# A change to a kernel

A Trainium2 kernel in raw Bass. Each change is traced through the code before it is run; then its result is given, and at the end why.

## The inputs

From the reference program:

~~~python
kernel_name = 'mk_recurrent_d2_jaxref_r8_09fd78'
~~~

The reference program's inputs, by name, type and shape:

~~~text
L0_attn_x: float32 [8, 256, 256]
L0_attn_Wq: float32 [256, 256]
L0_attn_Wk: float32 [256, 64]
L0_attn_Wv: float32 [256, 64]
L0_attn_Wo: float32 [256, 256]
L0_ffn_norm_w: float32 [256]
L0_ffn_gate_w: float32 [16, 256]
L0_ffn_gate_b: float32 [16]
L0_ffn_w1: float32 [16, 512, 256]
L0_ffn_b1: float32 [16, 512]
L0_ffn_w2: float32 [16, 256, 256]
L0_ffn_b2: float32 [16, 256]
L1_attn_wq: float32 [256, 256]
L1_attn_wk: float32 [256, 256]
L1_attn_wv: float32 [256, 256]
L1_attn_wo: float32 [256, 256]
L1_ffn_wq_gate: int32 [704, 256]
L1_ffn_s_gate: float32 [704]
L1_ffn_wq_up: int32 [704, 256]
L1_ffn_s_up: float32 [704]
L1_ffn_wq_down: int32 [256, 704]
L1_ffn_s_down: float32 [256]
~~~

## The kernel

This version passes the check below. Parts that the changes do not touch are left out, as marked.

~~~python
from contextlib import ExitStack
import numpy as np
import concourse.bass as bass
from concourse import mybir
ALU = mybir.AluOpType
ACT = mybir.ActivationFunctionType
AX = mybir.AxisListType
F32 = mybir.dt.float32
F32R = mybir.dt.float32r
BF16 = mybir.dt.bfloat16
I32 = mybir.dt.int32
U32 = mybir.dt.uint32
P = 128
B, T, D = 8, 256, 256
QT = T // P
KC = D // P
NT = B * QT
H0, G0, HD0 = 32, 8, 8
H1, HD1 = 16, 16
E, TOPK, I = 16, 4, 256
BLOCKS = NT * TOPK + E - 1
BPB = 12
HID = 704
HC = (HID + P - 1) // P
ROWS = [min(P, HID - c * P) for c in range(HC)]
# ... lines 26 to 30 left out
def build(nc, a, out):
    tokens = nc.dram_tensor("expert_tokens", [BLOCKS * P, 1], U32).ap()
    t_rows = nc.dram_tensor("normed_rows", [NT * P, D], F32).ap()
    y_rows = nc.dram_tensor("expert_rows", [BLOCKS * P, D], F32).ap()
    s_rows = nc.dram_tensor("attention_rows", [(NT + QT) * P, D], F32).ap()
    with ExitStack() as ctx:
        def sb(name, shape, dt=F32):
            return ctx.enter_context(nc.sbuf_tensor(name, shape, dt))
# ... lines 39 to 46 left out
        m["slots"] = sb("slots", [P, NT + QT, TOPK], U32)
        m["gates"] = sb("gates", [P, NT, TOPK])
        m["block_expert"] = sb("block_expert", [1, BLOCKS], I32)
        m["block_tokens"] = sb("block_tokens", [P, BLOCKS], U32)
        m["token_no"] = sb("token_no", [P, NT], U32)
        m["w_qkv"] = sb("w_qkv", [P, KC, D + 2 * G0 * HD0])
        m["w_o"] = sb("w_o", [P, QT, D])
# ... lines 54 to 56 left out
        m["top"] = sb("top", [P, NT, 8])
        m["chosen"] = sb("chosen", [P, NT, E])
        m["row_of"] = sb("row_of", [P, NT, E])
        m["row_list"] = sb("row_list", [P, NT, 8])
        m["last_block"] = sb("last_block", [P, E])
# ... lines 62 to 67 stand in the diff
        layer1(nc, a, m, y_rows, s_rows, out)
def sems(nc, ctx, names):
    return {n: ctx.enter_context(nc.semaphore(n)) for n in names}
class Chain:
    def __init__(self, eng, sem, base=0):
        self.eng, self.sem, self.base, self.n = eng, sem, base, 0
    def then(self, ins):
        self.n += 1
        ins.then_inc(self.sem, 1)
        return ins
    def wait(self):
        self.eng.wait_ge(self.sem, self.base + self.n)
# ... lines 80 to 85 stand in the diff
    c.link(nc.vector.tensor_scalar(y.bitcast(I32), w.bitcast(I32), -1.0, float(0x5F3759DF), ALU.mult, ALU.add))
    for _ in range(4):
        c.link(nc.vector.tensor_tensor(w, y, y, ALU.mult))
        c.link(nc.vector.scalar_tensor_tensor(out=w, in0=w, scalar=-0.5, in1=v, op0=ALU.mult, op1=ALU.mult))
        c.link(nc.vector.scalar_tensor_tensor(out=y, in0=w, scalar=1.5, in1=y, op0=ALU.add, op1=ALU.mult))
def route(nc, a, m, tokens, t_rows):
    x, mr, bank = m["x"], m["mean_rstd"], m["bank"]
    CH = 4
    with ExitStack() as ctx:
        def sb(name, shape, dt=F32):
            return ctx.enter_context(nc.sbuf_tensor(name, shape, dt))
        x_in = [ctx.enter_context(nc.semaphore(f"x_in{c}")) for c in range(NT // CH)]
        s = sems(nc, ctx, "consts_in cleared vec t_made stored_even stored_odd t_turned t_cols logit_psum "
                          "mask_bf counted attention_in "
                          "pool_set dma_zero".split())
# ... lines 101 to 122 left out
        before = sb("before", [P, P], BF16)
# ... lines 124 to 128 left out
        zeros = sb("zeros", [BLOCKS, P], U32)
        block = ctx.enter_context(nc.Block())
        xv = a["x"].rearrange("b (i p) d -> p (b i) d", p=P)
        @block.sync
        def _(sp):
            for name in ("t_made", "t_cols", "vec", "stored_even", "stored_odd"):
                sp.sem_inc(s[name], 1)
            sp.sem_inc(s["t_turned"], 1 + 1)
# ... lines 137 to 147 left out
            for dst, src in constants:
                sp.dma_start(dst, src).then_inc(s["consts_in"], 16)
            for dst, src in ((m["w_qkv"][:], a["wqkv0"].rearrange("(c p) n -> p c n", p=P)),
                             (m["w_o"][:], a["wo0"].rearrange("(c p) n -> p c n", p=P)),
                             (m["cos"][:], a["cos"]), (m["sin"][:], a["sin"])):
                sp.dma_start(dst, src).then_inc(s["attention_in"], 16)
# ... lines 154 to 166 left out
        def _(pool):
            pool.memset(zeros[:], 0).then_inc(s["pool_set"], 1)
            nc.gpsimd.memset(m["kT"][:].rearrange("p h g t -> p (h g t)").bitcast(F32), 0.0)
            nc.gpsimd.memset(m["v"][:], 0.0).then_inc(s["cleared"], 1)
            pool.wait_ge(s["cleared"], 1)
# ... lines 172 to 178 left out
        def _(pe):
# ... lines 180 to 200 left out
        def _(act):
# ... lines 202 to 209 left out
        def _(dve):
# ... lines 211 to 255 left out
            c.link(dve.tensor_copy(marks[:, :, 0:TOPK], top[:, :, 0:TOPK]))
# ... lines 257 to 263 left out
            for n in range(NT):
                c.link(dve.tensor_tensor(cum[:, n + 1, :], cum[:, n, :], tot[:, n, :], ALU.add))
            c.link(dve.tensor_tensor(cmp[:], cum[:, NT, :].unsqueeze(2).broadcast_to([P, E, NT]),
                                     multiples[:].unsqueeze(1).broadcast_to([P, E, NT]), ALU.is_gt))
            c.link(dve.tensor_reduce(need[:], cmp[:], AX.X, ALU.add))
            c.link(dve.tensor_tensor(cmp[:], need[:].unsqueeze(1).broadcast_to([P, E, E]), upto[:], ALU.mult))
            c.link(dve.tensor_reduce(end[:], cmp[:], AX.X, ALU.add))
            c.link(dve.tensor_tensor(start[:], end[:], need[:], ALU.subtract))
            c.link(dve.tensor_scalar(start[:], start[:], float(P), 1.0, ALU.mult, ALU.add))
            c.link(dve.tensor_tensor(where[:].rearrange("p n e -> p (n e)"), bank[2][:, 0:NT * E],
                                     cum[:, 0:NT, :].rearrange("p n e -> p (n e)"), ALU.add))
            c.link(dve.tensor_tensor(where[:], where[:], start[:].unsqueeze(1).broadcast_to([P, NT, E]), ALU.add))
# ... lines 276 to 279 left out
            dve.tensor_scalar(m["slots"][:, 0:NT, :], best[:, :, 0:TOPK], -1.0, None, ALU.add).then_inc(s["counted"], 2)
CONSTS = 13
def weave(attention, other, steps):
    tick, attending, beside = 0, True, True
    while attending or beside:
        if attending:
            attending = next(attention, "end") != "end"
        for _ in range(steps.get(tick, 0) if attending else 1):
            beside = beside and next(other, "end") != "end"
        tick += 1
def batches(eng, batch):
# ... lines 291 to 294 left out
    batch(B - 1, done, done // 2, BLOCKS - done)
def layer0(nc, a, m, tokens, t_rows, y_rows, s_rows):
# ... lines 297 to 305 left out
    with ExitStack() as ctx:
        def sb(name, shape, dt=F32):
            return ctx.enter_context(nc.sbuf_tensor(name, shape, dt))
        counts = ("xn_made xn_turned xn_cols qkv_psum rot v_made stacked q_turned q_cols k_turned k_cols "
                          "row_scores row_max max_turned max_rows shift_even shift_odd key_scores probs ctx_psum ctx_out "
                          "ctx_turned ctx_norm norm_steps s_psum s_made s_stored "
# ... lines 312 to 322 stand in the diff
        xn = sb("xn", [P, QT, D])
        xnT = sb("xnT", [P, KC, T])
        t1 = sb("rot_a", [P, ROT])
        t2 = sb("rot_b", [P, ROT])
        qT = sb("qT", [P, HJ, T], F32R)
        kT, v = m["kT"], m["v"]
# ... lines 329 to 331 left out
        ended = sb("ended", [1, BLOCKS, E])
        expert_no = sb("expert_no", [1, BLOCKS])
# ... lines 334 to 336 left out
        qs = shared[:, 0:2048].rearrange("p (i n) -> p i n", i=QT)
        ks = shared[:, 2048:2560].rearrange("p (i n) -> p i n", i=QT)
# ... lines 339 to 348 left out
        gate = sb("gate", [P, I])
        lin = sb("lin", [P, I])
        tanh = sb("tanh", [P, I])
        actd = sb("actd", [P, I])
        actT = sb("actT", [P, KC * P])
        y = sb("y", [P, D])
        back = sb("back", [BLOCKS, P], U32)
        back_f = sb("back_f", [BLOCKS, P])
        block = ctx.enter_context(nc.Block())
        @block.sync
        def _(sp):
            for name in counts:
                sp.sem_inc(s[name], 1)
# ... lines 362 to 365 left out
            for k in range(KC):
                sp.dma_start(w1[:, k, :], a["w1"][k * P:(k + 1) * P, :]).then_inc(s["experts_in"], 16)
            sp.wait_ge(s["parts"], 3)
            for k in range(KC):
                sp.dma_start(w2[:, k, :], a["w2"][k * P:(k + 1) * P, :]).then_inc(s["experts_in"], 16)
            def batch(b, first, pairs, blocks):
                def attention():
# ... lines 373 to 378 left out
                    for _ in range(33):
# ... lines 380 to 383 left out
                    for g in range(G0):
                        if 1 <= g < G0 - 1:
                            send_shift(g + 1)
                        for _ in range(4):
                            yield
                    for _ in range(4):
                        yield
                    sp.wait_ge(s["s_made"], 1 + b + 1)
                    sp.dma_start(s_rows.rearrange("(n p) d -> p n d", p=P)[:, bass.ds(b * QT, QT), :],
                                 s_sb[:]).then_inc(s["s_stored"], 16)
                    yield
                def experts():
                    yield
                    for k in range(blocks + 1 if blocks else 0):
# ... lines 398 to 403 left out
                        if k >= 1:
                            sp.wait_ge(s["y_made"], 1 + first + k)
                            sp.dma_start(y_rows[bass.ds((first + k - 1) * P, P), :], y[:]).then_inc(s["y_stored"], 16)
# ... lines 407 to 412 left out
            sp.wait_ge(s["y_stored"], 1 + 16 * BLOCKS)
        @block.gpsimd
        def _(pool):
            def gather(n, u):
                nc.gpsimd.tensor_copy(rows_no[:, u:u + 1], m["block_tokens"][:, bass.ds(n, 1)]).then_inc(s["picked"], 1)
                pool.wait_ge(s["picked"], 1 + 2 * n + 2)
                nc.gpsimd.tensor_tensor(carrier[:, 1:2], carrier[:, 0:1], carrier[:, 0:1], ALU.add).then_inc(s["picked"], 1)
                nc.gpsimd.indirect_dma_start(rows_in[:, u, :], None, t_rows,
                                             bass.IndirectOffsetOnAxis(rows_no[:, u:u + 1], 0)).then_inc(gathered[u], 16)
# ... lines 422 to 424 left out
            for n in range(NT):
                for k in range(TOPK):
                    pool.indirect_dma_start(tokens, bass.IndirectOffsetOnAxis(m["slots"][:, n, k:k + 1], 0),
                                            m["token_no"][:, n:n + 1], None).then_inc(s["scattered"], 16)
            pool.wait_ge(s["scattered"], 16 * NT * TOPK)
            pool.dma_start(back[:], tokens.rearrange("(n p) o -> n (p o)", p=P)).then_inc(s["tokens_back"], 16)
            pool.wait_ge(s["blocks_known"], 1)
            gather(0, 0)
            gather(1, 1)
            def batch(first, pairs, blocks, ahead):
                for k in range(blocks):
                    if k + 2 < blocks + ahead:
                        pool.wait_ge(s["rows_turned"], 1 + (first + k) + 1)
                        pool.wait_ge(gathered[k % 2], 16 * (pairs + k // 2 + 1))
                        gather(first + k + 2, k % 2)
            with pool.Fori(0, B - 2) as b:
                batch(b * BPB, b * (BPB // 2), BPB, 2)
            done = (B - 2) * BPB
# ... lines 443 to 448 stand in the diff
            def batch(b, first, pairs, blocks):
                def attention():
                    yield
                    pe.wait_ge(s["xn_made"], 1 + QT * b + QT)
# ... lines 453 to 461 left out
                    for i in range(QT):
                        for k in range(KC):
                            ins = pe.matmul(C[i][:, 0:QKV], xnT[:, k, i * P:(i + 1) * P], w_qkv[:, k, :],
# ... lines 465 to 469 left out
                    for f in range(4):
                        if f == 0:
                            pe.wait_ge(s["stacked"], 1 + 2 * b + 2)
                        for c in range(2):
                            for i in range(QT):
                                ins = pe.transpose(RING[f][:, (c * QT + i) * P:(c * QT + i + 1) * P],
                                                   qs[:, i, (2 * f + c) * P:(2 * f + c + 1) * P], m["ident"][:])
# ... lines 477 to 479 left out
                    for h in range(2):
                        for i in range(QT):
                            ins = pe.transpose(MISC[:, (h * QT + i) * P:(h * QT + i + 1) * P],
                                               ks[:, i, h * P:(h + 1) * P], m["ident"][:])
# ... lines 484 to 487 left out
                    for f in range(ROW_FILLS):
# ... lines 489 to 492 left out
                        if u == 0:
                            pe.matmul(o[:], qT[:, hj, 0:P], kT[:, hj // 4, :, 0:P], start=True, stop=False)
                            ins = pe.matmul(o[:], m["ident_bf"][:], m["row_mask"][:].unsqueeze(1).broadcast_to([P, 4, P]),
                                            start=False, stop=True)
                        else:
                            pe.matmul(o[:], qT[:, hj, P:T], kT[:, hj // 4, 2 * u - 2:2 * u, :], start=True, stop=False)
# ... lines 499 to 564 left out
                    if blocks == 0:
                        pe.wait_ge(s["tokens_f"], 1)
                        pe.transpose(TB[:, 0:BLOCKS], back_f[:], m["ident"][0:BLOCKS, 0:BLOCKS]).then_inc(s["tokens_turned"], 1)
# ... lines 568 to 619 left out
        def _(act):
            def batch(b, first, pairs, blocks):
                def attention():
# ... lines 623 to 644 left out
                    for g in range(G0):
                        for u in range(3):
# ... lines 647 to 650 left out
                            if u < 2:
                                dst = p0[:, g % 2, 2 * u:2 * u + 2, :].rearrange("p j q -> p (j q)")
                            else:
                                dst = p1[:, g % 2, :, :].rearrange("p j q -> p (j q)")
                            act.activation(dst, S[f % 2][:], ACT.Exp, scale=float(HD0) ** -0.5).then_inc(s["probs"], 1)
# ... lines 656 to 672 left out
                def experts():
# ... lines 674 to 681 left out
                    for k in range(blocks + 1 if blocks else 0):
# ... lines 683 to 697 left out
                        if k >= 1:
                            act.wait_ge(s["y_psum"], 1 + n)
                            act.wait_ge(s["y_stored"], 1 + 16 * (n - 1))
# ... lines 701 to 705 left out
        def _(dve):
            V = nc.vector
            def split_bias():
                dve.wait_ge(s["weights_in"], 16 * 4)
                b12, left, half = w2[:, 0, 0:768], w2[:, 0, 768:1536], w2[:, 0, 1536:1920].bitcast(BF16)
                V.tensor_copy(bias[:], b12).then_inc(s["parts"], 1)
                dve.wait_ge(s["parts"], 1)
# ... lines 713 to 716 left out
                V.tensor_copy(bias[32:64, :], half[32:64, :]).then_inc(s["parts"], 1)
                V.tensor_tensor(bias[64:96, :], left[64:96, :], half[64:96, :], ALU.subtract).then_inc(s["parts"], 1)
# ... lines 719 to 738 left out
            def batch(b, first, pairs, blocks):
# ... lines 740 to 766 left out
                def normalise(n):
# ... lines 768 to 771 left out
                    dst = cx[:, i, h * P:(h + 1) * P].rearrange("p (g j d) -> p j g d", g=4, j=4)
# ... lines 773 to 775 left out
                def attention():
# ... lines 777 to 794 left out
                    for g in range(2, 4):
                        r = slice(32 * g, 32 * g + 32)
                        V.tensor_copy(kT[r, :, g, :], MISC[r, :].rearrange("p (h t) -> p h t", h=2)).then_inc(s["k_cols"], 1)
                    yield
                    for f in range(ROW_FILLS):
# ... lines 800 to 804 left out
                        if u == 0:
                            dst, src = heads[:, 0, h, :, j], o[:].rearrange("p (g t) -> p g t", g=4)
                        else:
                            dst, src = heads[:, 1, h, 2 * u - 2:2 * u, j], o[:].rearrange("p (g t) -> p g t", g=2)
                        V.tensor_reduce(dst, src, AX.X, ALU.max, negate=True).then_inc(s["row_max"], 1)
# ... lines 810 to 831 left out
                    if first_batch:
                        dve.wait_ge(s["tokens_back"], 16)
                        V.tensor_copy(back_f[:], back[:]).then_inc(s["tokens_f"], 1)
                        dve.wait_ge(s["tokens_turned"], 1)
                        V.tensor_copy(m["block_tokens"][:], TB[:, 0:BLOCKS]).then_inc(s["blocks_known"], 1)
                    yield
                def experts():
                    yield
                    for k in range(blocks + 1 if blocks else 0):
                        n = first + k
                        if k < blocks:
                            dve.wait_ge(s["hidden"], 1 + n + 1)
                            dve.wait_ge(s["acted"], 1 + n)
                            V.tensor_scalar(gate[:], HB[:, 0:I], LIMIT, None, ALU.min).then_inc(s["gate_in"], 1)
                            V.tensor_scalar(lin[:], HB[:, I:2 * I], LIMIT, -LIMIT, ALU.min, ALU.max).then_inc(s["lin_in"], 1)
                            dve.wait_ge(s["lin_in"], 1 + n + 1)
                            V.tensor_scalar(lin[:], lin[:], 1.0, 0.5, ALU.add, ALU.mult).then_inc(s["lin_scaled"], 1)
# ... lines 849 to 851 left out
                        if k < blocks:
                            dve.wait_ge(s["tanh_done"], 1 + n + 1)
                            dve.wait_ge(s["act_turned"], 1 + n)
                            V.scalar_tensor_tensor(out=actd[:], in0=tanh[:], scalar=1.0, in1=gate[:],
                                                   op0=ALU.add, op1=ALU.mult).then_inc(s["mid"], 1)
# ... lines 857 to 863 left out
                assert c.n == STEPS, c.n
            batches(dve, batch)
def beside(attention, head, at):
    for tick, _ in enumerate(attention):
        if tick in at:
            next(head, None)
        yield
    assert next(head, None) is None
def layer1(nc, a, m, y_rows, s_rows, out):
# ... lines 873 to 879 left out
    CHOICES = QT * TOPK
    with ExitStack() as ctx:
        def sb(name, shape, dt=F32):
            return ctx.enter_context(nc.sbuf_tensor(name, shape, dt))
        counts = ("s_in picked1 head_steps steps1 f_made f_tanh x_made xn_made1 xn_turned1 xn_cols1 qk_psum v_psum "
                          "v_cols high_parts stacked1 q_turned1 q_cols1 k_turned1 k_low k_high row_scores1 row_max1 max_turned1 "
# ... lines 886 to 908 stand in the diff
        carrier = sb("carrier", [P, 2])
        ready = sb("ready", [P, 2])
# ... lines 911 to 918 stand in the diff
        nmax = sb("nmax1", [P, QT, H1])
        nmaxT = sb("nmaxT1", [H1, 3 * P], F32R)
        p0 = sb("p0_1", [P, 2, 4, T])
        p1 = sb("p1_1", [P, 2, 4, P])
        ctx_sb = sb("ctx_sb1", [P, 2, T])
# ... lines 924 to 930 left out
        down = sb("down", [P, QT, D])
        dtanh = sb("dtanh", [P, QT, D])
        dout = sb("dout", [P, QT, D])
        block = ctx.enter_context(nc.Block())
        @block.sync
        def _(sp):
            for name in counts:
                sp.sem_inc(s[name], 1)
# ... lines 939 to 952 stand in the diff
            rd = raw[:].rearrange("p c n -> p (c n)")
            for c in range(HC - 1):
                sp.dma_start(rd[:, c * D:(c + 1) * D], a["w_down"][c * P:(c + 1) * P, :]).then_inc(s["ffn_in"], 16)
            sp.wait_ge(s["cast"], 3)
            sp.dma_start(rd[0:ROWS[-1], 0:D], a["w_down"][(HC - 1) * P:, :]).then_inc(s["ffn_in"], 16)
            def next_rows(b):
                sp.wait_ge(s["x_made"], 1 + QT * b + QT)
                sp.dma_start(s0[:], sv[:, bass.ds(b * QT + QT, QT), :]).then_inc(s["s_in"], 16)
            def batch(b, last):
                def attention():
# ... lines 963 to 968 left out
                    for _ in range(26):
# ... lines 970 to 973 left out
                    for g in range(GROUPS):
                        if 1 <= g < GROUPS - 1:
                            send_shift(g + 1)
                        for _ in range(4):
                            yield
                    for _ in range(4):
# ... lines 980 to 984 left out
                    sp.dma_start(ov[:, bass.ds(b * QT, QT), :], dout[:]).then_inc(s["stored"], 16)
                    yield
                for _ in attention():
# ... lines 988 to 993 left out
            sp.wait_ge(s["s_in"], 1 + 16 * (B + 1))
        @block.gpsimd
        def _(pool):
            pool.memset(ready[:], 0.0).then_inc(s["picked1"], 1)
            pool.wait_ge(s["picked1"], 1 + 1)
# ... lines 999 to 1021 stand in the diff
                pool.wait_ge(s["f_made"], 1 + QT * b)
# ... lines 1023 to 1029 stand in the diff
                    yield
                    yield
                    pe.wait_ge(s["xn_made1"], 1 + QT * b + QT)
                    pe.wait_ge(s["s_made1"], 1 + b)
                    for k in range(KC):
# ... lines 1035 to 1041 left out
                    for i in range(QT):
                        for k in range(KC):
                            ins = pe.matmul(C[i][:], xnT[:, k, i * P:(i + 1) * P], w_qkv[:, k, 0:2 * D],
                                            start=(k == 0), stop=(k == KC - 1))
                        ins.then_inc(s["qk_psum"], 1)
                    for i in range(QT):
                        for k in range(KC):
                            ins = pe.matmul(MISC[:, i * D:(i + 1) * D], xnT[:, k, i * P:(i + 1) * P], w_qkv[:, k, 2 * D:],
# ... lines 1050 to 1055 left out
                    for f_ in range(8):
                        src = qs if f_ < 4 else ks
# ... lines 1058 to 1061 left out
                        for c in range(2):
                            for i in range(QT):
                                j = 2 * (f_ % 4) + c
                                ins = pe.transpose(RING[f_ % 4][:, (c * QT + i) * P:(c * QT + i + 1) * P],
                                                   src[:, i, j * P:(j + 1) * P], m["ident"][:])
# ... lines 1067 to 1070 left out
                    for f_ in range(ROW_FILLS):
# ... lines 1072 to 1074 left out
                        if f_ < GROUPS:
                            for c in range(2):
                                j = 2 * f_ + c
                                pe.matmul(o[:, c * T:(c + 1) * T], qT[:, j, 0:P], kT[:, j, :, 0:P], start=True, stop=False)
                                ins = pe.matmul(o[:, c * T:(c + 1) * T], m["ident_bf"][:],
                                                m["row_mask"][:].unsqueeze(1).broadcast_to([P, 2, P]), start=False, stop=True)
                        else:
                            j = f_ - GROUPS
                            pe.matmul(o[:], qT[:, j, P:T], kT[:, j, :, :], start=True, stop=False)
# ... lines 1084 to 1159 left out
                def feed_forward():
                    for c in range(HC + 2):
                        if c < HC:
                            r = ROWS[c]
                            if c == 0:
                                pe.wait_ge(s["xn_cols1"], 1 + b + 1)
                                pe.wait_ge(s["cast"], 4)
                            pe.wait_ge(s["hid_made"], 1 + HC * b + max(c - 1, 0))
# ... lines 1168 to 1172 left out
                        if c >= 2:
                            d_ = c - 2
                            r = ROWS[d_]
                            pe.wait_ge(s["hid_made"], 1 + HC * b + d_ + 1)
# ... lines 1177 to 1189 left out
        def _(act):
            def head(b):
                yield
                for i in range(QT):
                    act.wait_ge(s["f_made"], 1 + QT * b + i + 1)
                    act.activation(ft[:, i, :], f[:, i, :], ACT.Tanh, scale=0.5).then_inc(s["f_tanh"], 1)
                yield
            def batch(b, last):
                def attention():
# ... lines 1199 to 1210 left out
                    parts = "p (n r c d) -> p n r c d"
# ... lines 1212 to 1223 left out
                    for f_ in range(4):
                        act.wait_ge(s["k_turned1"], 1 + 4 * b + f_ + 1)
                        act.activation(kT[0:64, 2 * f_:2 * f_ + 2, 0, :], RING[f_ % 4][0:64, :].rearrange("p (c t) -> p c t", c=2),
                                       ACT.Copy).then_inc(s["k_low"], 1)
                        yield
                    for _ in range(ROW_FILLS + 1):
# ... lines 1230 to 1234 left out
                    for g in range(GROUPS):
                        for u in range(3):
# ... lines 1237 to 1240 left out
                            dst = (p0[:, g % 2, 2 * u:2 * u + 2, :] if u < 2 else p1[:, g % 2, :, :])
                            act.activation(dst.rearrange("p j q -> p (j q)"), S[f_ % 2][:], ACT.Exp,
                                           scale=float(HD1) ** -0.5).then_inc(s["probs1"], 1)
# ... lines 1244 to 1261 left out
                def feed_forward():
                    for c in range(HC):
                        r = ROWS[c]
                        if c == 0:
                            act.wait_ge(s["scales"], 4)
                        act.wait_ge(s["hid_psum"], 1 + HC * b + c + 1)
                        act.wait_ge(s["hid_mid"], 1 + HC * b + max(c - 1, 0))
# ... lines 1269 to 1273 left out
                weave(attention() if last else beside(attention(), head(b + 1), HEAD_AT), feed_forward(), FFN_AT)
            for _ in head(0):
                pass
            with act.Fori(0, B - 1) as b:
                batch(b, False)
            batch(B - 1, True)
# ... lines 1280 to 1296 stand in the diff
                                           ALU.subtract, ALU.mult))
                for k in range(TOPK):
                    c.wait()
                    for i in range(QT):
                        ins = V.scalar_tensor_tensor(out=f[:, i, :], in0=rows[:, i * TOPK + k, :],
                                                     scalar=m["gates"][:, bass.ds(b * QT + i, 1), k], in1=f[:, i, :],
                                                     op0=ALU.mult, op1=ALU.add)
                        if k < TOPK - 1:
                            c.then(ins)
# ... lines 1306 to 1311 stand in the diff
                                                  op0=ALU.add, op1=ALU.mult))
                c.wait()
                for i in range(QT):
                    c.then(V.scalar_tensor_tensor(out=ft[:, i, :], in0=ft[:, i, :], scalar=0.5, in1=s0[:, i, :],
                                                  op0=ALU.mult, op1=ALU.mult))
                c.wait()
                for i in range(QT):
                    V.tensor_tensor(xs[i], xs[i], ft[:, i, :], ALU.add).then_inc(s["x_made"], 1)
# ... lines 1320 to 1329 left out
                c.link(V.tensor_scalar(ve[:], mv[:, 1, :], EPS, None, ALU.add))
# ... lines 1331 to 1336 left out
                assert c.n == HEAD, c.n
            def batch(b, last):
                c = Chain(dve, s["steps1"], 1 + b * STEPS)
                xs = [x[:, bass.ds(b * QT + i, 1), :].rearrange("p o d -> p (o d)") for i in range(QT)]
                def normalise(g):
                    dve.wait_ge(s["ctx_turned1"], 1 + GROUPS * b + g + 1)
                    o = MISC[:, 0:T].rearrange("p (i j r) -> p i j r", i=QT, j=4)
                    c.link(V.reciprocal(rec[:], o[:, :, :, HD1]))
                    V.tensor_tensor(cx[:, :, 64 * g:64 * g + 64].rearrange("p i (j d) -> p i j d", j=4), o[:, :, :, 0:HD1],
                                    rec[:].unsqueeze(3).broadcast_to([P, QT, 4, HD1]), ALU.mult).then_inc(s["ctx_norm1"], 1)
                def attention():
                    for _ in range(4):
                        yield
                    for i in range(QT):
                        dve.wait_ge(s["qk_psum"], 1 + QT * b + i + 1)
                        q = C[i][:, 0:D].rearrange("p (n o d) -> p n o d", o=1, d=HD1).broadcast_to([P, H1, 2, HD1])
                        k = C[i][:, D:2 * D].rearrange("p (n o d) -> p n o d", o=1, d=HD1).broadcast_to([P, H1, 2, HD1])
                        q4 = qs[:, i, :].rearrange("p (n r c d) -> p n r c d", r=2, c=2, d=HD1)
                        k4 = ks[:, i, :].rearrange("p (n r c d) -> p n r c d", r=2, c=2, d=HD1)
# ... lines 1356 to 1365 left out
                    for _ in range(4):
                        yield
                    for f_ in range(4):
                        dve.wait_ge(s["k_turned1"], 1 + 4 * b + f_ + 1)
                        V.tensor_copy(kT[64:P, 2 * f_:2 * f_ + 2, 1, :],
                                      RING[f_ % 4][64:P, :].rearrange("p (c t) -> p c t", c=2)).then_inc(s["k_high"], 1)
                        yield
                    for f_ in range(ROW_FILLS):
                        dve.wait_ge(s["row_scores1"], 1 + ROW_FILLS * b + f_ + 1)
                        o = RING[f_ % 4]
                        if f_ < GROUPS:
                            dst, src = nmax[:, 0, 4 * f_:4 * f_ + 4], o[:].rearrange("p (g t) -> p g t", g=4)
                        else:
                            j = f_ - GROUPS
                            dst, src = nmax[:, 1, 2 * j:2 * j + 2], o[:].rearrange("p (g t) -> p g t", g=2)
                        V.tensor_reduce(dst, src, AX.X, ALU.max, negate=True).then_inc(s["row_max1"], 1)
# ... lines 1382 to 1388 left out
                    for g in range(GROUPS):
                        for _ in range(3):
# ... lines 1391 to 1400 left out
                    for i in range(QT):
                        if i == 0:
                            dve.wait_ge(s["down_psum"], 1 + HC * b + HC)
                        V.tensor_tensor(down[:, i, :], DOWN[:, i * D:(i + 1) * D], s_down[:], ALU.mult).then_inc(s["down_made"], 1)
                    yield
                    for i in range(QT):
                        dve.wait_ge(s["out_tanh"], 1 + QT * b + i + 1)
                        V.scalar_tensor_tensor(out=dtanh[:, i, :], in0=dtanh[:, i, :], scalar=1.0, in1=down[:, i, :],
                                               op0=ALU.add, op1=ALU.mult).then_inc(s["out_mid"], 1)
# ... lines 1410 to 1416 left out
                    for i in range(QT):
                        V.tensor_tensor(dout[:, i, :], xs[i], dtanh[:, i, :], ALU.add).then_inc(s["out_made"], 1)
                    yield
                def feed_forward():
                    yield
                    for c_ in range(HC):
                        r = ROWS[c_]
                        HB = HIDDEN[c_ % 2]
                        dve.wait_ge(s["hid_tanh"], 1 + HC * b + c_ + 1)
                        dve.wait_ge(s["hid_made"], 1 + HC * b + c_)
                        V.scalar_tensor_tensor(out=hmid[0:r, :], in0=htanh[0:r, c_ % 2, :], scalar=1.0, in1=HB[0:r, 0:T],
                                               op0=ALU.add, op1=ALU.mult).then_inc(s["hid_mid"], 1)
                        dve.wait_ge(s["hid_mid"], 1 + HC * b + c_ + 1)
                        if c_ >= 2:
                            dve.wait_ge(s["down_psum"], 1 + HC * b + c_ - 1)
                        else:
                            dve.wait_ge(s["down_psum"], 1 + HC * b)
                        V.scalar_tensor_tensor(out=hid[0:r, c_ % 2, :], in0=HB[0:r, T:2 * T], scalar=s_both[0:r, c_:c_ + 1],
                                               in1=hmid[0:r, :], op0=ALU.mult, op1=ALU.mult).then_inc(s["hid_made"], 1)
                        yield
# ... lines 1437 to 1443 stand in the diff
            V.scalar_tensor_tensor(out=s_both[:, 0:full], in0=s_gate[:, 0:full], scalar=0.5, in1=s_up[:, 0:full],
                                   op0=ALU.mult, op1=ALU.mult).then_inc(s["scales"], 1)
            V.scalar_tensor_tensor(out=s_both[0:ROWS[-1], full:], in0=s_gate[0:ROWS[-1], full:], scalar=0.5,
                                   in1=s_up[0:ROWS[-1], full:], op0=ALU.mult, op1=ALU.mult).then_inc(s["scales"], 1)
            dve.wait_ge(s["scales"], 2)
            V.tensor_scalar(s_gate[:, 0:full], s_gate[:, 0:full], 0.5, None, ALU.mult).then_inc(s["scales"], 1)
            V.tensor_scalar(s_gate[0:ROWS[-1], full:], s_gate[0:ROWS[-1], full:], 0.5, None, ALU.mult).then_inc(s["scales"], 1)
# ... lines 1451 to 1453 left out
def constants():
# ... lines 1455 to 1467 left out
    return {
# ... lines 1469 to 1474 left out
        "block_no": np.arange(BLOCKS, dtype=np.float32)[None],
# ... lines 1476 to 1480 left out
def layout(inputs):
    g = {k: np.asarray(v) for k, v in inputs.items()}
    wq = g["L0_attn_Wq"].reshape(D, 2, 4, 4, HD0).transpose(0, 1, 3, 2, 4).reshape(D, D)
    full = HID // P * P
    w1 = g["L0_ffn_w1"]
    return {
# ... lines 1487 to 1490 left out
        "w1": w1.reshape(E, I, 2, D).transpose(3, 0, 2, 1).reshape(D, E * 2 * I),
        "w2": g["L0_ffn_w2"].transpose(2, 0, 1).reshape(I, E * D),
        "b12": np.concatenate([g["L0_ffn_b1"].reshape(E, I, 2).transpose(0, 2, 1).reshape(E, 2 * I),
                               g["L0_ffn_b2"]], 1),
        "wqkv1": np.concatenate([g["L1_attn_wq"].T, g["L1_attn_wk"].T, g["L1_attn_wv"].T], 1),
        "wo1": g["L1_attn_wo"].T,
        "w_gate": g["L1_ffn_wq_gate"].T, "w_up": g["L1_ffn_wq_up"].T, "w_down": g["L1_ffn_wq_down"].T,
        **{name + end: part for name in ("s_gate", "s_up") for end, part in (
            ("", g["L1_ffn_" + name][:full].reshape(-1, P).T), ("_rest", g["L1_ffn_" + name][full:, None]))},
# ... lines 1500 to 1514 left out
~~~

## The check

Each version is built for the chip and then run in the instruction-level simulator with its race detector on. The run must end, and the outputs must be finite and agree with the reference within bounds. A version can fail by a data race, a semaphore race, a deadlock, NaN or inf, wrong values, a read of memory that it has not written, or a refusal by the build. The simulator fills memory that was never written with NaN and refuses most reads of bytes that still belong to an earlier tile. The race detector takes semaphore waits and drains, with what follows from them, as order. Queue order serves between TensorE's matmuls and transposes, except in the row-tile case below; on another engine it does not order a compute instruction's write after an earlier compute instruction's read, whatever the distance. It also counts as data races, when nothing orders them, two engines on one PSUM bank and 32-partition quadrant, reads included; two matmuls from different row tiles of one tiling mode into one bank and quadrant; and two Pool instructions in which different Q7 cores both read or both write the same 16 partitions, the cores being counted from each operand's start partition. A wait on an engine's compute instruction covers its earlier compute instructions. Most reads of SBUF or PSUM bytes last written under another tensor's name are refused, padding included.

## Change 1, to the kernel above

~~~diff
--- before.py
+++ after.py
@@ -62,6 +62,7 @@
         m["block_no"] = sb("block_no", [1, BLOCKS])
         m["kT"] = sb("kT", [P, 2, 4, T], F32R)
         m["v"] = sb("v", [P, QT, G0, 32])
+        m["large"] = sb("large", [P, KC * E * 2 * I])
         m["bank"] = [ctx.enter_context(nc.psum_tensor(f"bank{i}", [P, 512], F32)) for i in range(8)]
         route(nc, a, m, tokens, t_rows)
         layer0(nc, a, m, tokens, t_rows, y_rows, s_rows)
@@ -80,6 +81,16 @@
     def link(self, ins):
         self.then(ins)
         self.wait()
+def layer1_data(m):
+    parts, at = {}, 0
+    for name, rows, columns in (("rows", QT * TOPK, D), ("s0", QT, D), ("w_qkv", KC, 3 * D), ("w_o", KC, D),
+                                ("raw", KC, HID), ("w_gate", KC, HID), ("w_up", KC, HID), ("w_down", HC, D),
+                                ("qs", QT, 4 * D), ("ks", QT, 4 * D), ("f", QT, D), ("ft", QT, D)):
+        parts[name] = m["large"][:, at:at + rows * columns].rearrange("p (r c) -> p r c", r=rows)
+        at += rows * columns
+    assert at <= KC * E * 2 * I
+    parts["raw"] = parts["raw"].bitcast(I32)
+    return parts
 RSQRT_STEPS = 14
 def rsqrt(nc, c, v, y, w):
     c.link(nc.vector.tensor_single_scalar(w.bitcast(I32), v.bitcast(I32), 1, ALU.logical_shift_right))
@@ -312,11 +323,11 @@
                           "picked rows_turned rows_cols hidden gate_in lin_in tanh_done lin_scaled mid acted "
                           "act_turned act_cols y_psum y_made y_stored").split()
         s = sems(nc, ctx, ["weights_in", "experts_in", "parts", "set", "bias_steps", "gate_steps", "exp_in", "exp_out", "experts_known", "gathered_even", "gathered_odd",
-                          "scattered", "tokens_back", "tokens_f", "tokens_turned", "blocks_known"] + counts)
+                          "scattered", "layer1_in", "tokens_back", "tokens_f", "tokens_turned", "blocks_known"] + counts)
         gathered = [s["gathered_even"], s["gathered_odd"]]
         w_qkv, w_o, cos, sin = m["w_qkv"], m["w_o"], m["cos"], m["sin"]
         shift_in = [s["shift_even"], s["shift_odd"]]
-        w1 = sb("w1", [P, KC, E * 2 * I])
+        w1 = m["large"][:].rearrange("p (k n) -> p k n", k=KC)
         w2 = sb("w2", [P, KC, E * D])
         pick = sb("pick", [P, E * P], BF16)
         bias = sb("bias", [P, 2 * I + D], BF16)
@@ -443,6 +454,15 @@
             batch(done, done // 2, BLOCKS - done, 0)
             pool.wait_ge(gathered[0], 16 * ((BLOCKS + 1) // 2))
             pool.wait_ge(gathered[1], 16 * (BLOCKS // 2))
+            pool.wait_ge(s["y_stored"], 1 + 16 * BLOCKS)
+            coming = layer1_data(m)
+            for i in range(QT):
+                for k in range(TOPK):
+                    pool.indirect_dma_start(coming["rows"][:, i * TOPK + k, :], None, y_rows,
+                                            bass.IndirectOffsetOnAxis(m["slots"][:, i, k:k + 1], 0)).then_inc(s["layer1_in"], 16)
+            for dst, src in (("w_qkv", "wqkv1"), ("w_o", "wo1"), ("raw", "w_gate")):
+                pool.dma_start(coming[dst], a[src].rearrange("(c p) n -> p c n", p=P)).then_inc(s["layer1_in"], 16)
+            pool.wait_ge(s["layer1_in"], 16 * (QT * TOPK + 3))
         @block.tensor
         def _(pe):
             pe.wait_ge(s["weights_in"], 16 * 4)
@@ -886,23 +906,16 @@
                           "max_rows1 shift_even1 shift_odd1 key_scores1 probs1 ctx_psum1 ctx_out1 ctx_turned1 ctx_norm1 "
                           "cx_turned cx_cols s_psum1 s_made1 "
                           "hid_psum hid_tanh hid_mid hid_made down_psum down_made out_tanh out_mid out_made stored").split()
-        s = sems(nc, ctx, ["attn_in", "ffn_in", "cleared", "cast", "scales", "scales_in", "rows_in1"] + counts)
+        s = sems(nc, ctx, ["ffn_in", "cleared", "cast", "scales", "scales_in", "rows_in1"] + counts)
         shift_in = [s["shift_even1"], s["shift_odd1"]]
-        w_qkv = sb("w_qkv1", [P, KC, 3 * D])
-        w_o = sb("w_o1", [P, KC, D])
-        raw = sb("raw", [P, KC, HID], I32)
-        w_gate = sb("w_gate1", [P, KC, HID])
-        w_up = sb("w_up1", [P, KC, HID])
-        w_down = sb("w_down1", [P, HC, D])
+        data = layer1_data(m)
+        w_qkv, w_o, raw, w_gate, w_up, w_down, s0, rows, f, ft, qs, ks = (
+            data[n] for n in "w_qkv w_o raw w_gate w_up w_down s0 rows f ft qs ks".split())
         s_gate = sb("s_gate", [P, HC])
         s_up = sb("s_up", [P, HC])
         s_both = sb("s_both", [P, HC])
         s_down = sb("s_down", [P, D])
-        s0 = sb("s0", [P, QT, D])
         rows_no = sb("rows_no1", [P, CHOICES], U32)
-        rows = sb("rows1", [P, CHOICES, D])
-        f = sb("f", [P, QT, D])
-        ft = sb("ft", [P, QT, D])
         stats = sb("stats1", [P, QT, 6])
         mv = sb("mv", [P, 2, QT])
         ve = sb("ve1", [P, QT])
@@ -911,8 +924,6 @@
         w2 = sb("w_2", [P, QT])
         xn = sb("xn1", [P, QT, D])
         xnT = sb("xnT1", [P, KC, T])
-        qs = sb("qs1", [P, QT, 4 * D])
-        ks = sb("ks1", [P, QT, 4 * D])
         qT = sb("qT1", [P, PAIRS, T], F32R)
         kT = sb("kT1", [P, PAIRS, 2, T], F32R)
         v = sb("v1", [P, QT, H1, 32])
@@ -939,14 +950,11 @@
             sv = s_rows.rearrange("(n p) d -> p n d", p=P)
             ov = out.rearrange("b (i p) d -> p (b i) d", p=P)
             sp.dma_start(s0[:], sv[:, 0:QT, :]).then_inc(s["s_in"], 16)
-            sp.dma_start(w_qkv[:], a["wqkv1"].rearrange("(c p) n -> p c n", p=P)).then_inc(s["attn_in"], 16)
-            sp.dma_start(w_o[:], a["wo1"].rearrange("(c p) n -> p c n", p=P)).then_inc(s["attn_in"], 16)
             full = HID // P
             for name, dst in (("s_gate", s_gate), ("s_up", s_up)):
                 sp.dma_start(dst[:, 0:full], a[name]).then_inc(s["scales_in"], 16)
                 sp.dma_start(dst[0:ROWS[-1], full:], a[name + "_rest"]).then_inc(s["scales_in"], 16)
             sp.dma_start(s_down[:], a["s_down"].partition_broadcast(P)).then_inc(s["scales_in"], 16)
-            sp.dma_start(raw[:], a["w_gate"].rearrange("(c p) n -> p c n", p=P)).then_inc(s["ffn_in"], 16)
             sp.wait_ge(s["cast"], 1)
             sp.dma_start(raw[:], a["w_up"].rearrange("(c p) n -> p c n", p=P)).then_inc(s["ffn_in"], 16)
             sp.wait_ge(s["cast"], 2)
@@ -999,23 +1007,25 @@
             def gather_rows(b):
                 nc.gpsimd.tensor_copy(rows_no[:], m["slots"][:, bass.ds(b * QT, QT), :].rearrange("p i k -> p (i k)")
                                       ).then_inc(s["picked1"], 1)
-                pool.wait_ge(s["picked1"], 1 + 2 * b + 2)
+                pool.wait_ge(s["picked1"], 1 + 2 * b)
                 nc.gpsimd.tensor_tensor(ready[:, 1:2], ready[:, 0:1], ready[:, 0:1], ALU.add).then_inc(s["picked1"], 1)
                 for c in range(CHOICES):
                     nc.gpsimd.indirect_dma_start(rows[:, c, :], None, y_rows,
                                                  bass.IndirectOffsetOnAxis(rows_no[:, c:c + 1], 0)).then_inc(s["rows_in1"], 16)
-                pool.wait_ge(s["rows_in1"], 16 * CHOICES * (b + 1))
-            gather_rows(0)
+                pool.wait_ge(s["rows_in1"], 16 * CHOICES * b)
+            pool.memset(kT[:].rearrange("p h g t -> p (h g t)").bitcast(F32), 0.0).then_inc(s["cleared"], 1)
+            pool.memset(v[:], 0.0).then_inc(s["cleared"], 1)
+            pool.wait_ge(s["cleared"], 2)
+            pool.memset(v[:, :, :, HD1:HD1 + 1], 1.0).then_inc(s["cleared"], 1)
             full = HID // P
+            nc.gpsimd.tensor_scalar(w_gate[:], raw[:], -128.0, None, ALU.add).then_inc(s["cast"], 1)
             pool.wait_ge(s["ffn_in"], 16)
-            nc.gpsimd.tensor_scalar(w_gate[:], raw[:], -128.0, None, ALU.add).then_inc(s["cast"], 1)
-            pool.wait_ge(s["ffn_in"], 16 * 2)
             nc.gpsimd.tensor_scalar(w_up[:], raw[:], -128.0, None, ALU.add).then_inc(s["cast"], 1)
             rd = raw[:].rearrange("p c n -> p (c n)")
-            pool.wait_ge(s["ffn_in"], 16 * (2 + full))
+            pool.wait_ge(s["ffn_in"], 16 * (1 + full))
             nc.gpsimd.tensor_scalar(w_down[:, 0:full, :].rearrange("p c n -> p (c n)"), rd[:, 0:full * D], -128.0, None,
                                     ALU.add).then_inc(s["cast"], 1)
-            pool.wait_ge(s["ffn_in"], 16 * (3 + full))
+            pool.wait_ge(s["ffn_in"], 16 * (2 + full))
             nc.gpsimd.tensor_scalar(w_down[0:ROWS[-1], full, :], rd[0:ROWS[-1], 0:D], -128.0, None,
                                     ALU.add).then_inc(s["cast"], 1)
             with pool.Fori(1, B) as b:
@@ -1023,7 +1033,6 @@
                 gather_rows(b)
         @block.tensor
         def _(pe):
-            pe.wait_ge(s["attn_in"], 32)
             pe.wait_ge(s["cleared"], 3)
             def batch(b, last):
                 def attention():
@@ -1280,17 +1289,15 @@
         @block.vector
         def _(dve):
             V = nc.vector
-            V.memset(kT[:].rearrange("p h g t -> p (h g t)").bitcast(F32), 0.0).then_inc(s["cleared"], 1)
-            V.memset(v[:], 0.0).then_inc(s["cleared"], 1)
-            dve.wait_ge(s["cleared"], 2)
-            V.memset(v[:, :, :, HD1:HD1 + 1], 1.0).then_inc(s["cleared"], 1)
             HEAD = QT * (TOPK + 2 + 2) + 3 + RSQRT_STEPS
             STEPS = 2 + GROUPS
-            def head(b):
+            def head(b, first=False):
                 c = Chain(dve, s["head_steps"], 1 + b * HEAD)
                 xs = [x[:, bass.ds(b * QT + i, 1), :].rearrange("p o d -> p (o d)") for i in range(QT)]
-                dve.wait_ge(s["rows_in1"], 16 * CHOICES * (b + 1))
-                dve.wait_ge(s["s_in"], 1 + 16 * (b + 1))
+                if first:
+                    assert b == 0
+                else:
+                    dve.wait_ge(s["rows_in1"], 16 * CHOICES * b)
                 for i in range(QT):
                     n = b * QT + i
                     c.then(V.tensor_scalar(f[:, i, :], xs[i], mr[:, 0, bass.ds(n, 1)], mr[:, 1, bass.ds(n, 1)],
@@ -1306,6 +1313,7 @@
                         else:
                             ins.then_inc(s["f_made"], 1)
                 yield
+                dve.wait_ge(s["s_in"], 1 + 16 * (b + 1))
                 for i in range(QT):
                     dve.wait_ge(s["f_tanh"], 1 + QT * b + i + 1)
                     c.then(V.scalar_tensor_tensor(out=ft[:, i, :], in0=ft[:, i, :], scalar=1.0, in1=f[:, i, :],
@@ -1437,7 +1445,7 @@
                     yield
                 weave(attention() if last else beside(attention(), head(b + 1), HEAD_AT), feed_forward(), FFN_AT)
                 assert c.n == STEPS, (c.n, STEPS)
-            for _ in head(0):
+            for _ in head(0, first=True):
                 pass
             full = HID // P
             dve.wait_ge(s["scales_in"], 16 * 5)
~~~

### Trace

1. The hunks in order.
- `m["large"]`, [P, 16384] fp32, is allocated for the whole kernel.
- `layer1_data` cuts twelve views out of it, with `raw` viewed as I32.
- Layer 0 gets the semaphore `layer1_in`, and `w1` becomes a view of `large`.
- The layer 0 Pool tail waits `y_stored`, then issues 8 gathers and 3 weight loads into `large` and waits for them.
- Layer 1 drops `attn_in` and twelve tensors, which become views.
- SP drops the loads of `wqkv1`, `wo1` and `w_gate`.
- Pool drops `gather_rows(0)`, takes over the memsets of `kT` and `v`, and has new counts on `picked1`, `rows_in1` and `ffn_in`.
- PE drops its `attn_in` wait.
- DVE drops the memsets. Its head waits `rows_in1` at 16 * CHOICES * b unless first, and waits `s_in` later.

2. Size of the views. KC * E * 2 * I = 2 * 16 * 512 = 16384. The running `at` is 2048, 2560, 4096, 4608, 6016, 7424, 8832, 10368, 12416, 14464, 14976, 15488. So `assert at <= KC * E * 2 * I` holds and the views are disjoint. Each offset is a whole number of 4-byte words, and `bitcast(I32)` keeps the element size.

3. Space. Layer 0 swaps `w1` for `large` of equal size, 64 KiB per partition, so its sum is unchanged. Layer 1 loses 15488 words of tensors and gains 16384, a growth of 896 * 4 = 3584 bytes. Its printed large parts are `large` 64 KiB, `kT1` 16, `qT1` 8, `p0_1` 8, `p1_1` 4, `v1` 4 and about 12 KiB of `xn1`, `xnT1`, `ctx_sb1` and the outputs' tiles, beside a few tens of KiB in `m`. That is far below the roughly 208 KiB the Trainium skill (SBUF) gives as usable. Route grows by 64 KiB but does not hold the 32 KiB `w2` or the expert tiles. Its left-out tensors cannot be summed.

4. Can the new Pool DMAs overwrite `w1` while PE still reads it? They come after `pool.wait_ge(s["y_stored"], 1 + 16 * BLOCKS)`, i.e. 1265 with BLOCKS = 79. The start value 1 is from `sp.sem_inc`. Each block adds 16, so 1265 needs all 79 stores complete. The store of block 78 follows `sp.wait_ge(s["y_made"], ...)`, `y` follows `act.wait_ge(s["y_psum"], 1 + n)`, and `y_psum` comes from PE after every hidden matmul. The last `w1` read therefore precedes the first overwrite. The bias split reads `w2`, not `w1`.

5. Is `y_rows` complete when gathered? A DMA's semaphore may be trusted only at its full count, by the Trainium skill (DMA: Bandwidth & Descriptors), and 1265 is the full count of all stores. The offsets `m["slots"][:, i, k:k + 1]` are a [P, 1] U32 column written in route; the token scatter uses the same form. The destination `i * TOPK + k` matches the old order `p i k -> p (i k)` with b = 0. DRAM rows come from blocks 0 to 78, all written.

6. Do the eleven transfers get waited for correctly? They share `layer1_in`, and the only wait is `16 * (QT * TOPK + 3)` = 176 = 11 * 16, the total, so no partial count is trusted. They write disjoint views. The three loads keep the earlier source layouts: [256, 768], [256, 256] and [256, 704] rearranged to 128 partitions, KC = 2. The old loads of the same pairs were on SP, whose queue cannot cast, so no dtype changes. The Pool queue may do plain copies. Descriptor counts are a few hundred rows each, well short of a carveout worry.

7. Do layer 1's other engines see these bytes? Pool waits 176 before it leaves layer 0's `nc.Block`, and the new block starts after all engines leave. The exit of the block is not printed as code. Layer 1 already reads `m["slots"]`, `x` and DRAM rows across that boundary with no wait in layer 1, so the later layer rests on the same boundary. All bytes are under the name `large`, including the parts first written as `w1`, so no foreign name is read.

8. `picked1` in layer 1. It starts at 1, and the memset of `ready` makes 2. At b = 1 the copy makes 3 and the wait is 1 + 2 * 1 = 3; the `tensor_tensor` makes 4. At b = 2 the copy makes 5 and the wait is 5. At b = 7 the copy makes 15 and the wait is 15. Each wait has one way to be met and also covers the previous `ready` write.

9. `rows_in1`. Eight gathers add 128 per trip. Trip b = 1 waits for 128, b = 7 for 896. DVE `head(b)` waits `16 * CHOICES * b`, matching. A gather into `rows` at b follows `pool.wait_ge(s["f_made"], 1 + QT * b)`, which is 3 at b = 1. Head 0 gives two increments of `f_made` on its last reads, so `rows` has been read. `rows_no` is rewritten only after the previous trip's full wait.

10. Casts. Pool casts `w_gate` from `raw`, whose load it awaited itself in step 6; `cast` = 1. SP waits 1 and loads `w_up`, so `ffn_in` = 16, and Pool waits 16. `cast` = 2 lets SP issue five `w_down` pieces, making 96 = 16 * (1 + 5). `cast` = 3 lets the rest go, 112 = 16 * (2 + 5). `cast` = 4. PE waits `cast` 4 for the feed-forward. No cycle arises, as Pool's memsets before the casts wait only on themselves and on SP's starting `sem_inc` of `picked1`, which waits on nothing.

11. The memsets moved from DVE to Pool. DVE's own writes of `kT[64:P, ...]` used to follow its memsets directly. Are they now unordered against Pool? They follow `dve.wait_ge(s["k_turned1"], ...)`. PE raises that after `pe.wait_ge(s["cleared"], 3)`, and 3 needs the third Pool memset, itself after `pool.wait_ge(s["cleared"], 2)`. ACT's `kT[0:64]` writes wait on the same semaphore. The printed code hides the `v` writers; their source is `MISC` filled by PE matmuls after the same wait, with `v_psum` as its semaphore. The order therefore carries through. The memsets start at partition 0, target SBUF fp32, and the ones are written only after the zeros are waited for, so the Q7 cores keep their own 16 partitions.

12. PE without `attn_in`: `w_qkv` and `w_o` come from step 6. The remaining `cleared` wait stays ahead of the batches.

13. The DVE head's later `s_in` wait. Before the `yield` it reads `xs`, `rows` and gates, and writes `f`; `s0` is first read in `in1=s0[:, i, :]`, after the wait. Head 0 needs 17 = 1 + 16. SP reloads `s0` only after `x_made`, raised after that read. Moving the wait later cannot add a cycle, and the chain count `HEAD` has no entry for it. `ft` in `large` is written by ACT after `f_made`, as before.

14. Weighing. Counts, lifetimes and names all close. The riskiest new access is the Pool DMA into `large` over `w1`, closed by `pool.wait_ge(s["y_stored"], 1 + 16 * BLOCKS)`. Next is Pool's memset of `kT` against DVE's later write, closed through `pe.wait_ge(s["cleared"], 3)`. What remains is route's unseen space and hidden uses of the views. The forecast is a pass.

Verdict before the run: it passes the check (chance of passing: 87 in 100).

### Result

The version failed with a semaphore race.

~~~text
SemaphoreRace: Activation (I-5707) waits for semaphore $187 f_made >= 2, which can be met by SP (I-4890) (incremented it to 1), DVE (I-5987) (incremented it to 2) and also by DVE (I-5987) (incremented it to 2), DVE (I-5988) (incremented it to 3): on hardware the wait may pass after either.
~~~

## Trying a fix

Activation waits in `head(0)` for `f_made` >= 2, meant as SP's starting `sem_inc` (to 1) plus DVE I-5987. DVE's I-5987 and I-5988 can also supply 2 without SP's increment. `Chain` waits on `head_steps` need SP's `sem_inc` for that name only, and `f_made` stands after it in `counts`. Before, DVE waited for `s_in` >= 17 ahead of both; SP issues that DMA after its whole `sem_inc` loop. The change moved this wait behind the `f_made` increments, and step 13 looked only at `s0`. DVE must be ordered after SP's loop before its first `f_made`. A wait in the `first` branch does this once, leaves later heads alone, and also covers `f_tanh` through ACT and PE's counts through `xn_made1`, where `attn_in` was dropped.

~~~diff
--- before.py
+++ after.py
@@ -1297,4 +1297,5 @@
                 if first:
                     assert b == 0
+                    dve.wait_ge(s["s_in"], 1 + 16)
                 else:
                     dve.wait_ge(s["rows_in1"], 16 * CHOICES * b)
~~~

The count 17 needs SP's start value and the whole first `s0` load, which SP issues after every starting increment, so both DVE increments of `f_made` follow SP's. No cycle arises: the load waits on nothing from layer 1. Later `s_in` increments follow `x_made`, hence this wait. Space is unchanged. What remains is a second fault in left-out lines or in PE's start without `attn_in`, though its first printed wait, `xn_made1`, is ordered behind DVE. Chance of passing: 86 in 100.

The patched version passed the check.

The run confirms that ordering DVE behind SP's loop clears the message; the patched version was not run on a chip. For the check it cures the fault, with more order than needed: the first head again waits for the `s0` load, where `dve.wait_ge(s["stored"], 1)`, on the last name in `counts`, would likely do. PE's first printed wait is `pe.wait_ge(s["cleared"], 3)`; `xn_made1` comes later. Step 13 also tested for a cycle.

## Why change 1 failed

The rule: for a wait for at least a count, an increment that the wait did not count is safe when it is ordered after the wait, or after the increments that the wait counted. Here ACT's wait for 2 counts SP's start increment and DVE's first, and DVE's second was ordered neither after that wait nor after SP's increment. Before the change, DVE's waits on `rows_in1` and on `s_in` stood ahead of the head's first work, and the second put SP's whole start-up loop before it.

By the code's arithmetic a chip is not harmed here (not run). Without SP's 1, ACT's first wait needs both DVE increments, so it passes later than intended, and `f[:, 0, :]` is already written.

On a chip. Only the checker objects to this; by the code and the pages no harm to the result on a chip follows (not run).

The trace in hindsight. Step 13 went wrong. It saw in the later `s_in` wait a guard for `s0` ("`s0` is first read in `in1=s0[:, i, :]`, after the wait") and tested the move for a cycle. It did not ask what else the old wait ordered. The printed `sp.sem_inc(s[name], 1)` loop, the order of names in `counts`, and `ins.then_inc(s["f_made"], 1)` standing before the moved wait show it.

Step 14's "Counts, lifetimes and names all close" falls with it. Step 8 checked `picked1` soundly: the wait before the loop, for 2, forces SP's increment. Step 9's counts hold too. Step 7 leaned partly on what layer 1 already did across the block boundary, which is not a proof. The sums of steps 2, 3, 6 and 10 recount correctly. The patched version passed, so the run showed no second fault behind this one.

To carry over. When one engine gives counters their start values and a wait on another engine is moved or dropped, list every increment that engine makes before its next wait tied to the end of that start-up loop. For each such counter, check whether its waits can be met without the start increment.
